# A change to a kernel

A Trainium2 kernel in raw Bass. Each change is traced through the code before it is run; then its result is given, and at the end why.

## The inputs

From the reference program:

~~~python
kernel_name = 'mk_adaln_d2_jaxref_r8_e52c53'
~~~

The reference program's inputs, by name, type and shape:

~~~text
L0_attn_hidden_states: float32 [2, 1024, 256]
L0_attn_W_qkvz: float32 [256, 12288]
L0_attn_W_ba: float32 [256, 64]
L0_attn_conv_w: float32 [8192, 4]
L0_attn_dt_bias: float32 [32]
L0_attn_A_log: float32 [32]
L0_attn_norm_weight: float32 [128]
L0_attn_W_out: float32 [4096, 256]
L0_ffn_W_up: float32 [256, 256]
L0_ffn_W_down: float32 [256, 256]
L0_ffn_W_gate: float32 [8, 256]
L0_ffn_W_expert: float32 [256, 256]
L0_c: float32 [2, 256]
L0_wmod: float32 [256, 1536]
L1_attn_Wq: float32 [256, 256]
L1_attn_bq: float32 [256]
L1_attn_Wk: float32 [256, 64]
L1_attn_bk: float32 [64]
L1_attn_Wv: float32 [256, 64]
L1_attn_bv: float32 [64]
L1_attn_Wo: float32 [256, 256]
L1_attn_bo: float32 [256]
L1_ffn_gate_w: float32 [256, 8]
L1_ffn_w_gate: float32 [8, 256, 176]
L1_ffn_w_up: float32 [8, 256, 176]
L1_ffn_w_down: float32 [8, 176, 256]
L1_c: float32 [2, 256]
L1_wmod: float32 [256, 1536]
~~~

## The kernel

This version passes the check below. Parts that the changes do not touch are left out, as marked.

~~~python
from contextlib import ExitStack
import numpy as np
import concourse.bass as bass
from concourse import mybir
F32 = mybir.dt.float32
BF16 = mybir.dt.bfloat16
I32 = mybir.dt.int32
U32 = mybir.dt.uint32
ALU = mybir.AluOpType
ACT = mybir.ActivationFunctionType
AX = mybir.AxisListType
P = 128
# ... lines 13 to 15 left out
T = 1024
CH = T // P
HK = 16
RATIO = 2
# ... lines 20 to 25 stand in the diff
EPS = 1e-6
def half(x, level, second):
    s = 1 << level
    return x.rearrange("p (q two s) -> p q two s", two=2, s=s)[:, :, int(second), :]
class Shared:
    pass
def wait_apart(eng, sh, s, value):
    eng.wait_ge(s, value)
    eng.sem_inc(sh.apart, 1)
def setup_phase(nc, A, sh, sem):
    with ExitStack() as ctx:
        def sb(name, shape, dt=F32):
            return ctx.enter_context(nc.sbuf_tensor(name, shape, dt))
# ... lines 39 to 46 left out
        loaded, c_e, c_s, c_r, mods, gates_ps, gates_sb, done, sgn = (
            sem(n) for n in ("set_loaded", "set_cexp", "set_csilu", "set_crep", "set_mods", "set_gps",
                             "set_gsb", "set_done", "set_sign"))
        block = ctx.enter_context(nc.Block())
        count = [0]
        @block.sync
        def _(sp):
            loads = [
# ... lines 55 to 66 stand in the diff
            act.activation(c_exp[:], c_t[:].rearrange("p l k b -> p (l k b)"), ACT.Exp, scale=-1.0).then_inc(c_e, 1)
        @block.tensor
        def _(pe):
            pe.wait_ge(loaded, n_loaded)
# ... lines 71 to 124 left out
def ln_phase(nc, A, sh, sem):
    with ExitStack() as ctx:
        def sb(name, shape, dt=F32):
            return ctx.enter_context(nc.sbuf_tensor(name, shape, dt))
# ... lines 129 to 143 left out
        (loaded, st, mv, veps, rs, nm, tr, ht, ba_mm, ba_sb, neg, vec, cum, ex) = (
            sem(n) for n in ("ln_loaded", "ln_st", "ln_mvs", "ln_veps", "ln_rs", "ln_nm", "ln_trs", "ln_ht",
                             "ln_bamm", "ln_basb", "gt_neg", "gt_vec", "gt_cum", "gt_exp"))
        h_out = [sem(f"ln_hout{b}") for b in range(B)]
        ident = sh.masks[:, 0:P]
# ... lines 149 to 161 left out
        def _(dve):
            with dve.Fori(0, CH) as c:
                for b in range(B):
                    n = c * B + b
                    xt = sh.x[:, bass.ds(c, 1), b, :]
# ... lines 167 to 169 left out
                for b in range(B):
                    n = c * B + b
                    xt = sh.x[:, bass.ds(c, 1), b, :]
# ... lines 173 to 198 left out
            for kh in range(HK):
                ins = dve.tensor_tensor(hbr(w1)[:, kh], ba[:, kh, :, :, 1, :].rearrange("p c b r -> p (c b) r"),
# ... lines 201 to 215 left out
            for kh in range(HK):
                ins = dve.scalar_tensor_tensor(hbr(g_flat[:])[:, kh], hbr(w0)[:, kh], -1.0,
# ... lines 218 to 277 left out
def delta_phase(nc, A, sh, sem):
    with ExitStack() as ctx:
        def sb(name, shape, dt=F32):
            return ctx.enter_context(nc.sbuf_tensor(name, shape, dt))
        raw = sb("raw", [P, 4, B, T + 3])
# ... lines 283 to 289 left out
        conv = sb("conv", [P, 4, B, P])
        qkv = [sb(f"qkv{p}", [P, 4, B, P]) for p in range(2)]
# ... lines 292 to 297 left out
        g_below = sb("g_below", [P, M, P])
        decay = sb("decay", [P, M, P])
        kkq = sb("kkq", [P, 2, B, P])
# ... lines 301 to 308 stand in the diff
        k_dec = [sb(f"k_dec{p}", [P, B, RATIO, P]) for p in range(2)]
        v_beta = sb("v_beta", [P, M, P])
        rhs = sb("rhs", [P, M, P])
        u = sb("u", [P, M, P])
        qs = sb("qs", [P, M, P])
# ... lines 314 to 323 left out
        bank = [ctx.enter_context(nc.psum_tensor(f"bank{k}", [P, 512], F32)) for k in range(8)]
        y = sh.y
        ident = sh.masks[:, 0:P]
        below = sh.masks[:, 3 * P + P:5 * P]
        upto = sh.masks[:, 3 * P:4 * P]
        kkq_mask = sh.masks[:, P:3 * P].rearrange("p (a n) -> p a n", a=2)
# ... lines 330 to 347 stand in the diff
            body(1, 1, True, True, True, False)
            with eng.Fori(0, (STEPS - 4) // 2) as j:
# ... lines 350 to 356 left out
        def _(sp):
# ... lines 358 to 370 left out
            def weights(kh, first):
                src = A["L0_attn_W_qkvz"].rearrange("(k p) n -> p k n", p=P)
# ... lines 373 to 375 left out
            def weights_z(kh, first):
                src = A["L0_attn_W_qkvz"].rearrange("(k p) n -> p k n", p=P)
# ... lines 378 to 380 left out
            def weights_out(kh, first):
                src = A["L0_attn_W_out"].rearrange("(h r e) n -> e h r n", e=P, r=RATIO)
# ... lines 383 to 391 left out
            with sp.Fori(1, HK) as kh:
# ... lines 393 to 395 left out
                weights_out(kh, False)
                with sp.Fori(0, CH // 2 - 1) as cc:
# ... lines 398 to 404 stand in the diff
            def project(i, p, ct):
                j = ct // 2
# ... lines 407 to 413 left out
                mm.then_inc(pe_proj, 1)
            def weights_count(i):
# ... lines 416 to 475 stand in the diff
                    pe.wait_ge(ld_const, 16)
                    for ct in range(4):
                        project(0, 0, ct)
                def keys_state():
                    if prev2:
                        pe.wait_ge(dve_s, i - 1)
# ... lines 482 to 487 left out
                    if cur:
                        pe.wait_ge(act_raw, 2 * i + 2)
                    for b in range(B):
                        mm = pe.matmul(bank[1][:, b * 256:(b + 1) * 256], qt(q, b), state[:, b].rearrange("p r e -> p (r e)"),
                                       start=True, stop=True)
                    mm.then_inc(pe_qs, 1)
# ... lines 494 to 501 stand in the diff
                    if not prev:
                        pe.wait_ge(ld_h[p], 16)
                    else:
                        pe.wait_ge(dve_zs, i)
# ... lines 506 to 530 left out
                def turn_decay():
                    pe.wait_ge(act_dec, i + 1)
                    pe.wait_ge(dve_kkq, i + 1)
                    for m in range(M):
                        mm = pe.transpose(bank[5][:, cols(m)], decay[:, m, :], ident)
                    mm.then_inc(pe_dt, 1)
                def turn_m():
                    pe.wait_ge(dve_m, i + 1)
                    if prev:
                        pe.wait_ge(dve_z_l, LATE * (i - 1) + 1)
# ... lines 541 to 553 stand in the diff
                        pe.wait_ge(act_u, i - 1)
                        pe.wait_ge(dve_y, i - 1)
                    elif prev:
                        pe.wait_ge(dve_v, i)
                    for m in range(M):
                        mm = pe.transpose(bank[3][:, cols(m)], qkv[p][:, 2 + m % RATIO, m // RATIO, :], ident)
                    mm.then_inc(pe_v, 1)
                def updates():
                    pe.wait_ge(dve_rhs, i)
                    pe.wait_ge(act_r_l, LATE * i)
                    if cur:
                        pe.wait_ge(dve_v, i + 1)
# ... lines 566 to 572 stand in the diff
                    pe.wait_ge(pl_kd, i)
                    if cur:
                        pe.wait_ge(act_k, i + 1)
                    for m in range(M):
                        mm = pe.matmul(bank[4][:, cols(m)], k_dec[q][:, m // RATIO, m % RATIO, :], u[:, m, :],
# ... lines 578 to 593 left out
                def project_output():
# ... lines 595 to 606 left out
                    mm.then_inc(pe_y, 1)
                def project_next(ct):
                    if ct == 0:
                        pe.wait_ge(*((dve_rhs, i) if prev else (act_raw, 1)))
                    if ct == 2:
                        pe.wait_ge(*((dve_qs, i) if prev else (act_raw, 2)))
# ... lines 613 to 670 stand in the diff
            def raw_copy(i, j):
                act.wait_ge(pe_proj, 4 * i + 2 * j + 2)
                c = i % CH
                for a in range(2):
                    mm = act.activation(raw[:, 2 * j + a, :, bass.ds(c * P + 3, P)],
                                        bank[j][:, a * 256:(a + 1) * 256].rearrange("p (b t) -> p b t", b=B), ACT.Copy)
                mm.then_inc(act_raw, 1)
            def conv_tanh(i, p, j):
# ... lines 679 to 698 stand in the diff
                    for j in range(2):
# ... lines 700 to 705 stand in the diff
                        act.wait_ge(pl_kd, i)
                    act.activation(k_norms[:], bank[4][:, 0:B * P + 2 * B], ACT.Copy).then_inc(act_k, 1)
                    act.wait_ge(pe_dd, i + 1)
                    act.activation(decay[:].rearrange("p m s -> p (m s)"), bank[7][:], ACT.Exp).then_inc(act_dec, 1)
# ... lines 710 to 743 stand in the diff
            def convolve(i, p, j, taps_now):
                c = i % CH
                if 0 in taps_now:
                    dve.wait_ge(act_raw, 2 * i + j + 1)
                    if j == 0:
                        dve.wait_ge(ld_taps[p], 16 * (i // 2 + 1))
                for tap in taps_now:
                    for a in range(2):
                        n = 8 * j + 2 * tap + a
                        src = raw[:, 2 * j + a, :, bass.ds(c * P + tap, P)]
                        dst = conv[:, 2 * j + a]
                        w = taps[p][:, 2 * j + a, tap:tap + 1]
                        if tap == 0:
                            dve.tensor_scalar(dst, src, w, None, ALU.mult).then_inc(dve_conv, 1)
                        else:
                            dve.wait_ge(dve_conv, 16 * i + n - 1)
                            dve.scalar_tensor_tensor(dst, src, w, dst, ALU.mult, ALU.add).then_inc(dve_conv, 1)
            def conv_silu(i, p, j):
                dve.wait_ge(act_conv, 2 * i + j + 1)
                f = lambda t: t[:, 2 * j:2 * j + 2].rearrange("p a b t -> p (a b t)")
                dve.scalar_tensor_tensor(f(qkv[p]), f(qkv[p]), 1.0, f(conv), ALU.add, ALU.mult).then_inc(dve_qkv, 1)
# ... lines 765 to 781 stand in the diff
                    dve.tensor_scalar(norm_w[:], norm_w[:], float(P) ** 0.5, None, ALU.mult)
                    dve.memset(y[:], 0.0).then_inc(dve_init, 1)
                    dve.wait_ge(dve_init, 1)
                    dve.sem_inc(dve_y, 1)
                    for j in range(2):
                        convolve(0, 0, j, range(4))
# ... lines 788 to 793 stand in the diff
                        mm = dve.scalar_tensor_tensor(rhs[:, m, :], bank[0][:, cols(m)],
# ... lines 795 to 801 stand in the diff
                    dve.tensor_tensor(qs[:], bank[1][:].rearrange("p (m e) -> p m e", m=M),
                                      qs_scale[q][:].rearrange("p b r -> p (b r)").unsqueeze(2).to_broadcast([P, M, P]),
                                      ALU.mult).then_inc(dve_qs, 1)
                if cur:
                    dve.wait_ge(pe_kkq, i + 1)
                    dve.tensor_tensor(kkq[:], bank[5][:].rearrange("p (a b s) -> p a b s", a=2, b=B),
                                      kkq_mask.unsqueeze(2).to_broadcast([P, 2, B, P]), ALU.mult).then_inc(dve_kkq, 1)
                    dve.wait_ge(act_dec, i + 1)
                    dve.wait_ge(dve_kkq, i + 1)
                    dve.wait_ge(pl_sc, 4 * i + 2)
                    for m in range(M):
# ... lines 813 to 849 stand in the diff
                        b, r = m // RATIO, m % RATIO
                        mm = dve.scalar_tensor_tensor(state[:, b, r, :], state[:, b, r, :], gate[q][:, 5, b, r:r + 1],
# ... lines 852 to 860 stand in the diff
                    for b in range(B):
# ... lines 862 to 873 stand in the diff
        def _(pool):
            def body(i, p, nxt, cur, prev, prev2):
                q = 1 - p
                def below_sums(n, r, first):
                    pool.wait_ge(ld_gate[r], 16 * (n // 2 + 1))
                    if not first:
                        pool.wait_ge(pe_dd, n)
                    pool.tensor_tensor(g_below[:], below.unsqueeze(1).to_broadcast([P, M, P]),
                                       gate[r][:, 1].rearrange("p b r -> p (b r)").unsqueeze(2).to_broadcast([P, M, P]),
                                       ALU.mult).then_inc(pl_g, 1)
                if cur:
                    pool.wait_ge(dve_qkv, 2 * i + 1)
                    if prev:
                        pool.wait_ge(pe_k, i)
# ... lines 888 to 893 stand in the diff
                    pool.tensor_tensor(rnorm[p][:].rearrange("p a b -> p (a b)"), norms,
                                       sh.pw[:, 2:3].to_broadcast([P, 4]), ALU.add).then_inc(pl_rn, 1)
                    pool.wait_ge(pl_rn, 2 * i + 1)
                    pool.tensor_tensor(rnorm[p][:].rearrange("p a b -> p (a b)"), rnorm[p][:].rearrange("p a b -> p (a b)"),
                                       sh.pw[:, 0:1].to_broadcast([P, 4]), ALU.pow).then_inc(pl_rn, 1)
                    pool.wait_ge(pl_rn, 2 * i + 2)
# ... lines 900 to 904 left out
                    pool.tensor_tensor(qs_scale[p][:], gate[p][:, 3], rq, ALU.mult).then_inc(pl_sc, 1)
                    pool.wait_ge(pl_sc, 4 * i + 3)
                    pool.tensor_tensor(ks_scale[p][:], gate[p][:, 2], beta_r2[p][:], ALU.mult).then_inc(pl_sc, 1)
                if prev2:
                    pool.wait_ge(dve_o, i - 1)
                    pool.wait_ge(dve_zs, i - 1)
                    if not isinstance(i, int) or i > 2:
                        pool.wait_ge(pl_x, i - 2)
# ... lines 913 to 925 stand in the diff
                    pool.tensor_tensor(o_rnorm[:], o_rnorm[:], sh.pw[:, 0:1].to_broadcast([P, M]), ALU.pow).then_inc(pl_on, 1)
                    pool.wait_ge(pl_on, 2 * i - 2)
                    pool.tensor_tensor(scaled[:], gated[:].rearrange("p (m e) -> p m e", m=M),
                                       o_rnorm[:].unsqueeze(2).to_broadcast([P, M, P]), ALU.mult).then_inc(pl_x, 1)
                if cur:
                    if prev2:
# ... lines 932 to 950 left out
        mm = pe.transpose(bank[:, k * P:(k + 1) * P], sh.normed[w][:, k * P:(k + 1) * P], sh.masks[:, 0:P])
    mm.then_inc(S.turn, 1)
def ln_modulate(dve, sh, w, n, bank, dst, layer, half_of_layer, b, S):
    dve.wait_ge(S.turn, n + 1)
    for k in range(KT):
        ins = dve.tensor_scalar(dst[:, k, :], bank[:, k * P:(k + 1) * P], sh.mod[:, layer, 3 * half_of_layer + 1, k, b:b + 1],
# ... lines 957 to 968 left out
def ffn0_phase(nc, A, sh, sem):
    with ExitStack() as ctx:
        def sb(name, shape, dt=F32):
            return ctx.enter_context(nc.sbuf_tensor(name, shape, dt))
# ... lines 973 to 996 left out
        bank = [[ctx.enter_context(nc.psum_tensor(f"f0_{n}{w}", [P, 512], F32)) for w in range(W)] for n in "ab"]
        neg, loaded, yg, x1, mm_up, relu, mm_down, lg, tops, ex, rt, sh_sb, moe, x2, mm_qkv, qk_sb, v_sb, split, stored, init = (
            sem("f0_" + n) for n in ("neg", "loaded", "yg", "x1", "mm_up", "relu", "mm_down", "lg", "tops", "ex", "rt", "shsb", "moe",
                                     "x2", "mm_qkv", "qk_sb", "v_sb", "split", "stored", "init"))
        SA, SB = LnSems(sem, "f0a"), LnSems(sem, "f0b")
        block = ctx.enter_context(nc.Block())
        tiles = [(w, w // B, w % B) for w in range(W)]
        def xt(c, b, t):
            return t[:, bass.ds(c, 1), b, :].rearrange("p a d -> p (a d)")
        @block.sync
        def _(sp):
# ... lines 1008 to 1013 left out
            for i in range(PARTS):
                for ct in range(3):
                    rows = P if ct < 2 else 64
# ... lines 1017 to 1019 left out
        def _(dve):
# ... lines 1021 to 1027 left out
            with dve.Fori(0, NT // W) as it:
# ... lines 1029 to 1091 left out
                for w, dc, b in tiles:
                    col = bass.ds((it * (W // B) + dc) * P + b * T, P)
                    for k in range(PARTS):
                        if k == 2:
                            dve.wait_ge(split, it * 5 * W + 4 * W + w + 1)
                        ins = dve.tensor_copy(parts[:, k, :, col], qk_hi[k][w][:])
# ... lines 1098 to 1180 left out
def attention_phase(nc, A, sh, sem):
    with ExitStack() as ctx:
        def sb(name, shape, dt=F32):
            return ctx.enter_context(nc.sbuf_tensor(name, shape, dt))
# ... lines 1185 to 1198 left out
        t_ps = ctx.enter_context(nc.psum_tensor("t_ps", [P, 512], F32))
# ... lines 1200 to 1205 left out
        ident = sh.masks[:, 0:P]
# ... lines 1207 to 1424 left out
def ffn1_phase(nc, A, sh, sem, out):
    with ExitStack() as ctx:
        def sb(name, shape, dt=F32):
            return ctx.enter_context(nc.sbuf_tensor(name, shape, dt))
# ... lines 1429 to 1451 left out
        bank = [ctx.enter_context(nc.psum_tensor(f"f1_b{k}", [P, 512], F32)) for k in range(8)]
        loaded, tr, at_sb, mm_o, ob, og, x3, mm_r, lg, tops, idxs, ng, ex, rt, cb, ct_ps, ct_sb = (
            sem("f1_" + n) for n in ("loaded", "tr", "at_sb", "mm_o", "ob", "og", "x3", "mm_r", "lg", "tops", "idxs", "ng", "ex",
                                     "rt", "cb", "ct_ps", "ct_sb"))
        mm_g, mm_u, mm_c, tanh, sl, ccp, prod, hd, mm_y, yg, x4, stored = (
            sem("f1_" + n) for n in ("mm_g", "mm_u", "mm_c", "tanh", "sl", "ccp", "prod", "hd", "mm_y", "yg", "x4", "stored"))
        S = LnSems(sem, "f1")
# ... lines 1459 to 1572 left out
        def _(dve):
            dve.wait_ge(loaded, 128)
            with dve.Fori(0, ITS) as it:
# ... lines 1576 to 1613 left out
                for w in range(W):
                    for j in range(2):
                        ins = dve.tensor_scalar(comb[:, j, w, :], iota[:], idx_f[:, w, j:j + 1], wt[:, 1 + j, w:w + 1],
# ... lines 1617 to 1640 left out
def build(nc, A, out):
    held = []
    def sem(name):
        held.append(nc.alloc_semaphore(name=name))
        return held[-1]
# ... lines 1646 to 1650 left out
    with ExitStack() as top:
        sh = Shared()
        def sb(name, shape, dt=F32):
            return top.enter_context(nc.sbuf_tensor(name, shape, dt))
        sh.apart = top.enter_context(nc.semaphore("apart"))
        sh.masks = sb("masks_sb", [P, 6 * P])
        sh.mod = sb("mod", [P, 2, 6, KT, B])
        sh.gate = sb("mod_gate", [P, 2, 2, B, DIM])
        sh.pw = sb("pw", [P, 4])
        sh.x = sb("x_res", [P, CH, B, DIM])
# ... lines 1661 to 1667 stand in the diff
            ln_phase(nc, A, sh, sem)
            phase_end()
            delta_phase(nc, A, sh, sem)
            phase_end()
        sh.stats = [sb(f"stats{w}", [P, 6]) for w in range(W)]
        sh.mean_var = [sb(f"mean_var{w}", [P, 2]) for w in range(W)]
        sh.rstd = [sb(f"rstd{w}", [P, 1]) for w in range(W)]
        sh.normed = [sb(f"normed{w}", [P, DIM]) for w in range(W)]
        sh.v_aug = sb("v_aug", [P, NT, NG, 32])
        ffn0_phase(nc, A, sh, sem)
        sh.att = sb("attended", [P, NT, DIM])
        attention_phase(nc, A, sh, sem)
        ffn1_phase(nc, A, sh, sem, out)
def layouts(inp):
# ... lines 1682 to 1691 left out
    rows = lambda m: m.reshape(KT, P, -1).transpose(1, 0, 2)
# ... lines 1693 to 1700 left out
    d["f1_wd"] = a["L1_ffn_w_down"].reshape(FT, P, DIM).transpose(1, 0, 2)
    d["f1_expand"] = np.repeat(np.eye(E8, dtype=np.float32), FF, axis=1)
    d["f1_iota"] = np.tile(np.arange(E8, dtype=np.float32), (P, 1))
    i = np.arange(P)
    le = (i[:, None] <= i[None, :]).astype(np.float32)
# ... lines 1706 to 1717 stand in the diff
    from concourse.bass_utils import run_bass_kernel_spmd
    nc = bacc.Bacc("TRN2", target_bir_lowering=False, num_devices=1)
    arrays = {"in_" + name: a for name, a in layouts(inputs).items()}
    A = {name[3:]: nc.dram_tensor(name, a.shape, mybir.dt.from_np(a.dtype), kind="ExternalInput").ap() for name, a in arrays.items()}
# ... lines 1722 to 1724 left out
~~~

## The check

Each version is built for the chip and then run in the instruction-level simulator with its race detector on. The run must end, and the outputs must be finite and agree with the reference within bounds. A version can fail by a data race, a semaphore race, a deadlock, NaN or inf, wrong values, a read of memory that it has not written, or a refusal by the build. The simulator fills memory that was never written with NaN and refuses most reads of bytes that still belong to an earlier tile. The race detector takes semaphore waits and drains, with what follows from them, as order. Queue order serves between TensorE's matmuls and transposes, except in the row-tile case below; on another engine it does not order a compute instruction's write after an earlier compute instruction's read, whatever the distance. It also counts as data races, when nothing orders them, two engines on one PSUM bank and 32-partition quadrant, reads included; two matmuls from different row tiles of one tiling mode into one bank and quadrant; and two Pool instructions in which different Q7 cores both read or both write the same 16 partitions, the cores being counted from each operand's start partition. A wait on an engine's compute instruction covers its earlier compute instructions. Most reads of SBUF or PSUM bytes last written under another tensor's name are refused, padding included.

## Change 1, to the kernel above

~~~diff
--- before.py
+++ after.py
@@ -20,6 +20,10 @@
 STEPS = HK * CH
 M = B * RATIO
 LEVELS = 7
+SB = 32
+NB = P // SB
+FULL = (0, 5, 6)
+COMPACT = (1, 2, 3, 4)
 WCOL = 768
 QKV = 512
 LN_EPS = 1e-5
@@ -55,12 +59,12 @@
                 (c_t[:, 0], A["c0"]), (c_t[:, 1], A["c1"]),
                 (wmod[:, 0], A["L0_wmod"].rearrange("(k p) n -> p k n", p=P)),
                 (wmod[:, 1], A["L1_wmod"].rearrange("(k p) n -> p k n", p=P)),
-                (sh.masks[:], A["masks"]), (sh.level_masks[:], A["level_masks"]),
+                (sh.masks[:], A["masks"]), (sh.level_masks[:], A["level_masks"]), (sh.block_masks[:], A["block_masks"]),
             ] + [(sh.x[:, :, b], A["L0_attn_hidden_states"][b].rearrange("(c p) d -> p c d", p=P)) for b in range(B)]
             for dst, src in loads:
                 sp.dma_start(dst, src).then_inc(loaded, 16)
                 count[0] += 16
-        n_loaded = 16 * 8
+        n_loaded = 16 * 9
         @block.scalar
         def _(act):
             act.wait_ge(loaded, n_loaded)
@@ -301,8 +305,12 @@
         m_neg = [sb(f"m_neg{p}", [P, M, P]) for p in range(2)]
         a_t = [sb(f"a_t{p}", [P, B, RATIO, P]) for p in range(2)]
         z_neg = [sb(f"z_neg{l}", [P, M * P]) for l in range(LEVELS)]
-        r_inv = [sb(f"r_inv{p}", [P, M * P]) for p in range(2)]
-        t_inv = [sb(f"t_inv{p}", [P, M * P]) for p in range(2)]
+        r_inv = sb("r_inv", [P, M * P])
+        t_inv = sb("t_inv", [P, M * P])
+        m_cmp = sb("m_cmp", [P, P])
+        r_blk = sb("r_blk", [P, M * P])
+        r_cmp = sb("r_cmp", [P, P])
+        t_cmp = sb("t_cmp", [P, P])
         k_norms = sb("k_norms", [P, B * P + 2 * B])
         k_tok = k_norms[:, 0:B * P].rearrange("p (b d) -> p b d", b=B)
         norms = k_norms[:, B * P:]
@@ -330,18 +338,18 @@
         ones = sh.masks[:, 5 * P:5 * P + 1]
         ld_const, ld_wqkv, ld_wz, ld_wout = (sem(n) for n in ("ld_const", "ld_wqkv", "ld_wz", "ld_wout"))
         ld_h, ld_taps, ld_gate = ([sem(f"{n}{p}") for p in range(2)] for n in ("ld_h", "ld_taps", "ld_gate"))
-        (pe_proj, pe_z, pe_kkq, pe_dd, pe_v, pe_k, pe_dt, pe_lev_e, pe_lev_l, pe_inv_e, pe_inv_l, pe_ks, pe_qs, pe_u,
-         pe_s, pe_o, pe_xt, pe_y) = (
-            sem("pe_" + n) for n in ("proj", "z", "kkq", "dd", "v", "k", "dt", "lev_e", "lev_l", "inv_e", "inv_l", "ks",
-                                     "qs", "u", "s", "o", "xt", "y"))
-        act_raw, act_conv, act_dec, act_k, act_t_e, act_t_l, act_r_e, act_r_l, act_u, act_z, act_xt = (
-            sem("act_" + n) for n in ("raw", "conv", "dec", "k", "t_e", "t_l", "r_e", "r_l", "u", "z", "xt"))
-        (dve_conv, dve_qkv, dve_kkq, dve_m, dve_v, dve_a, dve_z_e, dve_z_l, dve_rhs, dve_qs, dve_s, dve_o, dve_zs,
+        (pe_proj, pe_z, pe_kkq, pe_dd, pe_v, pe_k, pe_dt, pe_lev_e, pe_lev_l, pe_inv_e, pe_inv_l, pe_tr, pe_rt, pe_ks, pe_qs,
+         pe_u, pe_s, pe_o, pe_xt, pe_y) = (
+            sem("pe_" + n) for n in ("proj", "z", "kkq", "dd", "v", "k", "dt", "lev_e", "lev_l", "inv_e", "inv_l", "tr", "rt",
+                                     "ks", "qs", "u", "s", "o", "xt", "y"))
+        act_raw, act_conv, act_dec, act_k, act_mc, act_rc, act_rx, act_rt, act_t_l, act_r_l, act_u, act_z, act_xt = (
+            sem("act_" + n) for n in ("raw", "conv", "dec", "k", "mc", "rc", "rx", "rt", "t_l", "r_l", "u", "z", "xt"))
+        (dve_conv, dve_qkv, dve_kkq, dve_m, dve_v, dve_a, dve_z_e, dve_t, dve_z_l, dve_rhs, dve_qs, dve_s, dve_o, dve_zs,
          dve_red, dve_y, dve_init) = (
-            sem("dve_" + n) for n in ("conv", "qkv", "kkq", "m", "v", "a", "z_e", "z_l", "rhs", "qs", "s", "o", "zs",
+            sem("dve_" + n) for n in ("conv", "qkv", "kkq", "m", "v", "a", "z_e", "t", "z_l", "rhs", "qs", "s", "o", "zs",
                                       "red", "y", "init"))
         (pl_sq, pl_rn, pl_sc, pl_g, pl_r, pl_kd, pl_gt, pl_gsq, pl_on, pl_x) = (
-            sem(n) for n in ("pl_sq", "pl_rn", "pl_sc", "pl_g", "pl_r", "pl_kd", "pl_gt", "pl_gsq", "pl_on", "pl_x"))
+            sem("pl_" + n) for n in ("sq", "rn", "sc", "g", "r", "kd", "gt", "gsq", "on", "x"))
         block = ctx.enter_context(nc.Block())
         def turns(eng, body):
             body(0, 0, True, True, False, False)
@@ -398,7 +406,8 @@
                     chunk(kh * CH + cc * 2 + 1, kh, cc * 2 + 1, 1, False)
                     chunk(kh * CH + cc * 2 + 2, kh, cc * 2 + 2, 0, False)
                 chunk(kh * CH + CH - 1, kh, CH - 1, 1, False)
-        EARLY, LATE = 4, LEVELS - 4
+        EARLY, LATE = 5, 2
+        GROWN = len(COMPACT)
         cols = lambda m: slice(m * P, (m + 1) * P)
         @block.tensor
         def _(pe):
@@ -416,60 +425,66 @@
                 return 16 * (i // CH + 1)
             def body(i, p, nxt, cur, prev, prev2):
                 q = 1 - p
-                def level(l, n, done):
-                    src = z_neg[0] if l == 1 else r_inv[n]
+                def level_block(l):
+                    if l == 1:
+                        pe.wait_ge(dve_z_e, EARLY * i + 1)
+                        pe.wait_ge(act_mc, i + 1)
+                    else:
+                        pe.wait_ge(act_rx, GROWN * i + l - 1)
+                    pe.wait_ge(dve_t, GROWN * i + l)
+                    src = z_neg[0] if l == 1 else r_blk
                     for m in range(M):
-                        mm = pe.matmul(bank[6][:, m * 64:(m + 1) * 64], m_neg[n][:, m, :],
+                        mm = pe.matmul(bank[6][SB * m:SB * (m + 1), 0:P], m_cmp[:, SB * m:SB * (m + 1)], src[:, cols(m)], start=True, stop=True)
+                    mm.then_inc(pe_lev_e, 1)
+                def grow_block(l):
+                    pe.wait_ge(dve_t, GROWN * i + l)
+                    pe.wait_ge(dve_z_e, EARLY * i + l + 1)
+                    if l == 1:
+                        pe.wait_ge(*((act_r_l, LATE * i) if prev else (act_dec, i + 1)))
+                    for b in range(NB):
+                        mm = pe.matmul(bank[7][SB * b:SB * (b + 1), 0:P], t_cmp[:, SB * b:SB * (b + 1)],
+                                       z_neg[l][:, b * P:(b + 1) * P], start=True, stop=True)
+                    mm.then_inc(pe_inv_e, 1)
+                def turn_r_blocks(l):
+                    pe.wait_ge(act_rc, GROWN * i + l + 1)
+                    if l == 0 and prev:
+                        pe.wait_ge(dve_z_l, LATE * i)
+                    pe.transpose(bank[6][:, P:2 * P], r_cmp[:], ident).then_inc(pe_tr, 1)
+                def turn_r():
+                    pe.wait_ge(act_rx, GROWN * i)
+                    for m in range(M):
+                        mm = pe.transpose(bank[7][:, cols(m)], r_blk[:, cols(m)], ident)
+                    mm.then_inc(pe_rt, 1)
+                def level_late(l):
+                    if l == 5:
+                        src = r_blk
+                        pe.wait_ge(dve_z_e, EARLY * i)
+                    else:
+                        src = r_inv
+                        pe.wait_ge(act_r_l, LATE * (i - 1) + 1)
+                        pe.wait_ge(pl_r, i)
+                        if cur:
+                            pe.wait_ge(dve_z_e, EARLY * i + 1)
+                    for m in range(M):
+                        mm = pe.matmul(bank[6][:, m * 64:(m + 1) * 64], m_neg[q][:, m, :],
                                        half(src[:, cols(m)], l, True), start=True, stop=True)
-                    mm.then_inc(done, 1)
-                def grow(l, n, done):
+                    mm.then_inc(pe_lev_l, 1)
+                def grow_late(l):
+                    pe.wait_ge(dve_z_l, LATE * (i - 1) + l - EARLY + 1)
+                    if l == 5:
+                        pe.wait_ge(act_rt, i)
+                        if cur:
+                            pe.wait_ge(act_dec, i + 1)
+                    else:
+                        pe.wait_ge(act_t_l, i)
                     for m in range(M):
-                        mm = pe.matmul(bank[7][:, m * 64:(m + 1) * 64], t_inv[n][:, cols(m)],
+                        mm = pe.matmul(bank[7][:, m * 64:(m + 1) * 64], t_inv[:, cols(m)],
                                        half(z_neg[l][:, cols(m)], l, True), start=True, stop=True)
                     if l < LEVELS - 1:
                         for m in range(M):
                             mm = pe.matmul(bank[7][:, 256 + m * 64:256 + (m + 1) * 64], z_neg[l][:, cols(m)],
-                                           half(t_inv[n][:, cols(m)], l, False), start=True, stop=True)
-                    mm.then_inc(done, 1)
-                def level_early(l):
-                    pe.wait_ge(dve_z_e, EARLY * i + l)
-                    if l > 1:
-                        pe.wait_ge(act_r_e, (EARLY - 1) * i + l - 1)
-                    if l == 2:
-                        pe.wait_ge(pl_r, i + 1)
-                    if prev and l < EARLY - 1:
-                        pe.wait_ge(dve_z_l, LATE * (i - 1) + l + 1)
-                    level(l, p, pe_lev_e)
-                def grow_early(l):
-                    pe.wait_ge(act_t_e, EARLY * i + l)
-                    pe.wait_ge(dve_z_e, EARLY * i + l + 1)
-                    if prev and l == 1:
-                        pe.wait_ge(act_t_l, (LATE - 1) * i)
-                    if prev and l == 2:
-                        pe.wait_ge(act_r_l, LATE * i)
-                    grow(l, p, pe_inv_e)
-                def level_late(l):
-                    k = l - EARLY
-                    if k == 0:
-                        pe.wait_ge(act_r_e, (EARLY - 1) * i)
-                        pe.wait_ge(dve_z_e, EARLY * i)
-                    else:
-                        pe.wait_ge(act_r_l, LATE * (i - 1) + k)
-                        if cur:
-                            pe.wait_ge(dve_z_e, EARLY * i + k)
-                    level(l, q, pe_lev_l)
-                def grow_late(l):
-                    k = l - EARLY
-                    pe.wait_ge(dve_z_l, LATE * (i - 1) + k + 1)
-                    if k == 0:
-                        pe.wait_ge(act_t_e, EARLY * i)
-                        if cur:
-                            pe.wait_ge(act_dec, i + 1)
-                    else:
-                        pe.wait_ge(act_t_l, (LATE - 1) * (i - 1) + k)
-                        if cur:
-                            pe.wait_ge(act_t_e, EARLY * i + k)
-                    grow(l, q, pe_inv_l)
+                                           half(t_inv[:, cols(m)], l, False), start=True, stop=True)
+                    mm.then_inc(pe_inv_l, 1)
                 kt = lambda pp, b: qkv[pp][:, 1, b, :]
                 qt = lambda pp, b: qkv[pp][:, 0, b, :]
                 if not prev and not prev2:
@@ -494,8 +509,7 @@
                 def exponents():
                     pe.wait_ge(pl_g, i + 1)
                     if prev:
-                        pe.wait_ge(act_t_e, EARLY * i)
-                        pe.wait_ge(act_r_e, (EARLY - 1) * i)
+                        pe.wait_ge(act_rt, i)
                     pe.matmul(bank[7][:], upto, g_below[:].rearrange("p m s -> p (m s)"), start=True, stop=True).then_inc(pe_dd, 1)
                 def project_z():
                     pe.wait_ge(ld_wz, weights_count(i))
@@ -541,13 +555,6 @@
                     for m in range(M):
                         mm = pe.transpose(bank[6][:, cols(m)], m_neg[p][:, m, :], ident)
                     mm.then_inc(pe_lev_e, 1)
-                def turn_blocks():
-                    pe.wait_ge(dve_z_e, EARLY * i + 1)
-                    if prev:
-                        pe.wait_ge(act_t_l, (LATE - 1) * (i - 1) + 1)
-                    for m in range(M):
-                        mm = pe.transpose(bank[7][:, cols(m)], z_neg[0][:, cols(m)], ident)
-                    mm.then_inc(pe_inv_e, 1)
                 def turn_v():
                     pe.wait_ge(dve_qkv, 2 * i + 2)
                     if prev2:
@@ -566,7 +573,7 @@
                     else:
                         pe.wait_ge(dve_y, i - 1)
                     for m in range(M):
-                        mm = pe.matmul(bank[3][:, cols(m)], r_inv[q][:, cols(m)], rhs[:, m, :], start=True, stop=True)
+                        mm = pe.matmul(bank[3][:, cols(m)], r_inv[:, cols(m)], rhs[:, m, :], start=True, stop=True)
                     mm.then_inc(pe_u, 1)
                 def state_update():
                     pe.wait_ge(act_u, i)
@@ -613,58 +620,60 @@
                     project(i + 1, q, ct)
                 if prev:
                     keys_state()
-                    level_late(4)
+                    turn_r()
+                    level_late(5)
                 if cur:
                     keys_tokens()
                     keys_keys()
                     exponents()
                     project_z()
                 if prev:
-                    grow_late(4)
-                if cur:
+                    grow_late(5)
+                if cur:
+                    turn_m()
                     turn_decay()
-                    turn_m()
                 if nxt:
                     project_next(0)
                 if prev:
-                    level_late(5)
-                if cur:
-                    turn_blocks()
+                    level_late(6)
                 if nxt:
                     project_next(1)
                 if prev:
-                    grow_late(5)
-                if cur:
-                    level_early(1)
+                    grow_late(6)
+                if cur:
+                    turn_r_blocks(0)
+                    turn_v()
+                    level_block(1)
                 if nxt:
                     project_next(2)
                 if prev:
-                    level_late(6)
-                if cur:
-                    grow_early(1)
-                    turn_v()
-                if prev:
-                    grow_late(6)
-                if cur:
-                    level_early(2)
+                    updates()
+                if cur:
+                    grow_block(1)
                 if nxt:
                     project_next(3)
-                if prev:
-                    updates()
-                if cur:
-                    grow_early(2)
+                if cur:
+                    turn_r_blocks(1)
+                    level_block(2)
                 if prev:
                     state_update()
+                if cur:
+                    grow_block(2)
                 if prev2:
                     turn_output()
                 if cur:
-                    level_early(3)
+                    turn_r_blocks(2)
+                    level_block(3)
                 if prev:
                     attend()
+                if cur:
+                    grow_block(3)
                 if prev2:
                     project_output()
                 if cur:
-                    grow_early(3)
+                    turn_r_blocks(3)
+                    level_block(4)
+                    grow_block(4)
             turns(pe, body)
         @block.scalar
         def _(act):
@@ -679,20 +688,30 @@
                 act.wait_ge(dve_conv, 16 * i + 8 * j + 8)
                 act.activation(qkv[p][:, 2 * j:2 * j + 2].rearrange("p a b t -> p (a b t)"),
                                conv[:, 2 * j:2 * j + 2].rearrange("p a b t -> p (a b t)"), ACT.Tanh, scale=0.5).then_inc(act_conv, 1)
-            def inverse(l, n, r_done, t_done):
-                act.activation(half(r_inv[n][:], l, True), bank[7][:, 0:256].rearrange("p (q s) -> p q s", s=1 << l),
-                               ACT.Copy).then_inc(r_done, 1)
-                if l < LEVELS - 1:
-                    act.activation(half(t_inv[n][:], l, False), bank[7][:, 256:512].rearrange("p (q s) -> p q s", s=1 << l),
-                                   ACT.Copy).then_inc(t_done, 1)
             def body(i, p, nxt, cur, prev, prev2):
                 q = 1 - p
-                def early(l):
-                    act.wait_ge(pe_inv_e, EARLY * i + l + 1)
-                    inverse(l, p, act_r_e, act_t_e)
+                def compact(src, dst, done):
+                    for b in range(NB):
+                        rows = slice(SB * b, SB * (b + 1))
+                        whole = src[rows] if len(src.shape) == 3 else src[rows].rearrange("p (m n) -> p m n", m=M)
+                        ins = act.activation(dst[rows].rearrange("p (m c) -> p m c", m=M), whole[:, :, rows], ACT.Copy)
+                    ins.then_inc(done, 1)
+                def grown(l):
+                    act.wait_ge(pe_inv_e, GROWN * i + l)
+                    if l < GROWN:
+                        act.activation(r_cmp[:], bank[7][:, 0:P], ACT.Copy).then_inc(act_rc, 1)
+                    for b in range(NB):
+                        rows = slice(SB * b, SB * (b + 1))
+                        ins = act.activation(r_blk[rows].rearrange("p (m n) -> p m n", m=M)[:, :, rows],
+                                             bank[7][rows, 0:P].rearrange("p (m c) -> p m c", m=M), ACT.Copy)
+                    ins.then_inc(act_rx, 1)
                 def late(l):
                     act.wait_ge(pe_inv_l, LATE * (i - 1) + l - EARLY + 1)
-                    inverse(l, q, act_r_l, act_t_l)
+                    act.activation(half(r_inv[:], l, True), bank[7][:, 0:256].rearrange("p (q s) -> p q s", s=1 << l),
+                                   ACT.Copy).then_inc(act_r_l, 1)
+                    if l < LEVELS - 1:
+                        act.activation(half(t_inv[:], l, False), bank[7][:, 256:512].rearrange("p (q s) -> p q s", s=1 << l),
+                                       ACT.Copy).then_inc(act_t_l, 1)
                 if not prev and not prev2:
                     act.wait_ge(ld_const, 16)
                     act.wait_ge(dve_init, 1)
@@ -700,6 +719,9 @@
                         raw_copy(0, j)
                     conv_tanh(0, 0, 0)
                     conv_tanh(0, 0, 1)
+                if prev:
+                    act.wait_ge(pe_rt, i)
+                    act.activation(t_inv[:], bank[7][:], ACT.Copy).then_inc(act_rt, 1)
                 if cur:
                     act.wait_ge(pe_k, i + 1)
                     if prev:
@@ -710,34 +732,35 @@
                     act.wait_ge(pe_z, i + 1)
                     act.activation(z_tanh[:], bank[2][:], ACT.Tanh, scale=0.5).then_inc(act_z, 1)
                 if prev:
-                    late(4)
-                if cur:
-                    act.wait_ge(pe_inv_e, EARLY * i + 1)
-                    act.activation(t_inv[p][:], bank[7][:], ACT.Copy).then_inc(act_t_e, 1)
+                    late(5)
+                if cur:
+                    act.wait_ge(dve_m, i + 1)
+                    compact(m_neg[p], m_cmp, act_mc)
+                    act.wait_ge(dve_z_e, EARLY * i + 1)
+                    compact(z_neg[0], r_cmp, act_rc)
                 if nxt:
                     raw_copy(i + 1, 0)
                 if prev:
-                    late(5)
-                if cur:
-                    early(1)
-                if prev:
                     late(6)
+                    act.wait_ge(pe_u, i)
+                    act.activation(u[:].rearrange("p m e -> p (m e)"), bank[3][:], ACT.Copy).then_inc(act_u, 1)
+                if cur:
+                    grown(1)
                 if nxt:
                     raw_copy(i + 1, 1)
-                if prev:
-                    act.wait_ge(pe_u, i)
-                    act.activation(u[:].rearrange("p m e -> p (m e)"), bank[3][:], ACT.Copy).then_inc(act_u, 1)
-                if cur:
-                    early(2)
+                if cur:
+                    grown(2)
                 if nxt:
                     conv_tanh(i + 1, q, 0)
                 if prev2:
                     act.wait_ge(pe_xt, i - 1)
                     act.activation(o_t[:].rearrange("p m t -> p (m t)"), bank[2][:], ACT.Copy, scale=norm_w[:]).then_inc(act_xt, 1)
+                if cur:
+                    grown(3)
                 if nxt:
                     conv_tanh(i + 1, q, 1)
                 if cur:
-                    early(3)
+                    grown(4)
             turns(act, body)
         @block.vector
         def _(dve):
@@ -765,17 +788,25 @@
             def join(l, produced, count, done):
                 wait_apart(dve, sh, produced, count)
                 src = half(bank[6][:], 0, True) if l == 0 else bank[6][:, 0:256].rearrange("p (q s) -> p q s", s=1 << l)
-                dve.copy_predicated(half(z_neg[l][:], l, True), sh.level_masks[:, l].rearrange("p (q s) -> p q s", s=1 << l),
+                dve.copy_predicated(half(z_neg[l][:], l, True), sh.level_masks[:, FULL.index(l)].rearrange("p (q s) -> p q s", s=1 << l),
                                     src).then_inc(done, 1)
             def body(i, p, nxt, cur, prev, prev2):
                 q = 1 - p
-                def join_early(l):
-                    join(l, pe_lev_e, EARLY * i + l + 1, dve_z_e)
+                def join_block(l):
+                    wait_apart(dve, sh, pe_lev_e, EARLY * i + l + 1)
+                    dve.copy_predicated(z_neg[l][:].rearrange("p (b m c) -> p b m c", b=NB, m=M),
+                                        sh.block_masks[:, l - 1].rearrange("p (m c) -> p m c", m=M).unsqueeze(1).to_broadcast([P, NB, M, SB]),
+                                        bank[6][:, 0:P].rearrange("p (b c) -> p b c", b=NB).unsqueeze(2).to_broadcast([P, NB, M, SB])
+                                        ).then_inc(dve_z_e, 1)
+                def blocks_t(l):
+                    dve.wait_ge(pe_tr, GROWN * i + l + 1)
+                    dve.tensor_copy(t_cmp[:], bank[6][:, P:2 * P]).then_inc(dve_t, 1)
                 def join_late(l):
                     join(l, pe_lev_l, LATE * (i - 1) + l - EARLY + 1, dve_z_l)
                 if not prev and not prev2:
                     dve.memset(raw[:, :, :, 0:3], 0.0)
                     dve.memset(state[:], 0.0)
+                    dve.memset(r_blk[:], 0.0)
                     for l in range(LEVELS):
                         dve.tensor_copy(z_neg[l][:].rearrange("p (m n) -> p m n", m=M), ident.unsqueeze(1).to_broadcast([P, M, P]))
                     dve.wait_ge(ld_const, 16)
@@ -788,6 +819,7 @@
                     for j in range(2):
                         conv_silu(0, 0, j)
                 if prev:
+                    dve.wait_ge(pl_sc, 4 * i)
                     dve.wait_ge(pe_ks, i)
                     dve.wait_ge(dve_v, i)
                     for m in range(M):
@@ -795,7 +827,7 @@
                                                       ks_scale[q][:, m // RATIO, m % RATIO:m % RATIO + 1], v_beta[:, m, :],
                                                       ALU.mult, ALU.add)
                     mm.then_inc(dve_rhs, 1)
-                    join_late(4)
+                    join_late(5)
                     if prev2:
                         dve.wait_ge(dve_o, i - 1)
                     dve.wait_ge(pe_qs, i)
@@ -813,37 +845,35 @@
                         mm = dve.scalar_tensor_tensor(m_neg[p][:, m, :], decay[:, m, :], beta_r2[p][:, m // RATIO, m % RATIO:m % RATIO + 1],
                                                       kkq[:, 0, m // RATIO, :], ALU.mult, ALU.mult)
                     mm.then_inc(dve_m, 1)
-                    join_early(0)
+                    join(0, pe_lev_e, EARLY * i + 1, dve_z_e)
                     dve.wait_ge(pe_dt, i + 1)
                     dve.tensor_tensor(a_t[p][:], bank[5][:].rearrange("p (b r t) -> p b r t", b=B, r=RATIO),
                                       kkq[:, 1].unsqueeze(2).to_broadcast([P, B, RATIO, P]), ALU.mult).then_inc(dve_a, 1)
-                if prev:
-                    join_late(5)
-                if cur:
                     if prev2:
                         dve.wait_ge(pl_gt, i - 1)
                     dve.wait_ge(act_z, i + 1)
                     dve.scalar_tensor_tensor(z_silu[p][:], z_tanh[:], 1.0, bank[2][:], ALU.add, ALU.mult).then_inc(dve_zs, 1)
-                if nxt:
-                    convolve(i + 1, q, 0, range(2))
-                if cur:
-                    join_early(1)
                 if prev2:
                     dve.wait_ge(pl_gsq, i - 1)
                     dve.tensor_reduce(o_norm[:], gated_sq[:], AX.X, ALU.add).then_inc(dve_red, 1)
                 if prev:
                     join_late(6)
                 if nxt:
-                    convolve(i + 1, q, 0, range(2, 4))
-                if cur:
+                    convolve(i + 1, q, 0, range(2))
+                if cur:
+                    blocks_t(0)
                     dve.wait_ge(pe_v, i + 1)
                     dve.tensor_tensor(v_beta[:], bank[3][:].rearrange("p (m e) -> p m e", m=M),
                                       beta_r[p][:].rearrange("p b r -> p (b r)").unsqueeze(2).to_broadcast([P, M, P]),
                                       ALU.mult).then_inc(dve_v, 1)
-                    join_early(2)
+                    join_block(1)
                 if nxt:
-                    convolve(i + 1, q, 1, range(2))
-                    conv_silu(i + 1, q, 0)
+                    convolve(i + 1, q, 0, range(2, 4))
+                if cur:
+                    blocks_t(1)
+                    join_block(2)
+                if nxt:
+                    convolve(i + 1, q, 1, range(1))
                 if prev:
                     dve.wait_ge(pe_s, i)
                     for m in range(M):
@@ -852,9 +882,13 @@
                                                       bank[4][:, cols(m)], ALU.mult, ALU.add)
                     mm.then_inc(dve_s, 1)
                 if cur:
-                    join_early(3)
+                    blocks_t(2)
                 if nxt:
-                    convolve(i + 1, q, 1, range(2, 4))
+                    conv_silu(i + 1, q, 0)
+                if cur:
+                    join_block(3)
+                if nxt:
+                    convolve(i + 1, q, 1, range(1, 4))
                 if prev:
                     dve.wait_ge(pe_o, i)
                     dve.wait_ge(dve_qs, i)
@@ -862,12 +896,15 @@
                         mm = dve.scalar_tensor_tensor(o[:, b * RATIO:(b + 1) * RATIO, :], bank[5][:, b * 256:(b + 1) * 256].rearrange("p (r e) -> p r e", r=RATIO),
                                                       rnorm[q][:, 0, b:b + 1], qs[:, b * RATIO:(b + 1) * RATIO, :], ALU.mult, ALU.add)
                     mm.then_inc(dve_o, 1)
+                if cur:
+                    blocks_t(3)
+                    join_block(4)
+                if nxt:
+                    conv_silu(i + 1, q, 1)
                 if prev2:
                     dve.wait_ge(pe_y, i - 1)
                     yt = y[:, bass.ds((i - 2) % CH, 1)].rearrange("p c b d -> p (c b d)")
                     dve.tensor_tensor(yt, bank[3][:], yt, ALU.add).then_inc(dve_y, 1)
-                if nxt:
-                    conv_silu(i + 1, q, 1)
             turns(dve, body)
             dve.wait_ge(dve_y, STEPS + 1)
         @block.gpsimd
@@ -888,6 +925,13 @@
                     pool.tensor_tensor(squares[:].rearrange("p a b t -> p (a b t)"), qkv[p][:, 0:2].rearrange("p a b t -> p (a b t)"),
                                        qkv[p][:, 0:2].rearrange("p a b t -> p (a b t)"), ALU.mult).then_inc(pl_sq, 1)
                     below_sums(i, p, not prev)
+                if prev:
+                    pool.wait_ge(act_rx, GROWN * i)
+                    if prev2:
+                        pool.wait_ge(pe_u, i - 1)
+                    pool.tensor_tensor(half(r_inv[:], 5, False), half(r_blk[:], 5, False),
+                                       sh.masks[:, 5 * P:5 * P + SB].unsqueeze(1).to_broadcast([P, 2 * M, SB]), ALU.mult).then_inc(pl_r, 1)
+                if cur:
                     pool.wait_ge(act_k, i + 1)
                     if prev2:
                         pool.wait_ge(dve_o, i - 1)
@@ -913,13 +957,6 @@
                     pool.tensor_tensor(gated[:], o[:].rearrange("p m e -> p (m e)"), z_silu[p][:], ALU.mult).then_inc(pl_gt, 1)
                     pool.wait_ge(pl_gt, i - 1)
                     pool.tensor_tensor(gated_sq[:].rearrange("p m e -> p (m e)"), gated[:], gated[:], ALU.mult).then_inc(pl_gsq, 1)
-                if cur:
-                    pool.wait_ge(dve_z_e, EARLY * i + 1)
-                    if prev2:
-                        pool.wait_ge(pe_u, i - 1)
-                    z0 = half(z_neg[0][:], 1, False)
-                    pool.tensor_tensor(half(r_inv[p][:], 1, False), z0, sh.masks[:, 5 * P:6 * P].unsqueeze(2).to_broadcast([P, P, 2]), ALU.mult).then_inc(pl_r, 1)
-                if prev2:
                     pool.wait_ge(dve_red, i - 1)
                     pool.tensor_tensor(o_rnorm[:], o_norm[:], sh.pw[:, 3:4].to_broadcast([P, M]), ALU.add).then_inc(pl_on, 1)
                     pool.wait_ge(pl_on, 2 * i - 3)
@@ -1661,7 +1698,8 @@
         sh.scratch = nc.dram_tensor("qk_rows", (PARTS, 2 * P + 64, B * T), BF16, kind="Internal").ap()
         sh.y = sb("y_res", [P, CH, B, DIM])
         with ExitStack() as first:
-            sh.level_masks = first.enter_context(nc.sbuf_tensor("level_masks_sb", [P, LEVELS, 256], I32))
+            sh.level_masks = first.enter_context(nc.sbuf_tensor("level_masks_sb", [P, len(FULL), 256], I32))
+            sh.block_masks = first.enter_context(nc.sbuf_tensor("block_masks_sb", [P, len(COMPACT), P], I32))
             setup_phase(nc, A, sh, sem)
             sh.h = first.enter_context(nc.sbuf_tensor("h_res", [P, KT, CH * B * P], F32))
             sh.gates = first.enter_context(nc.sbuf_tensor("gates_sb", [P, STEPS, 6, M], F32))
@@ -1706,12 +1744,17 @@
     sl = (i[:, None] > i[None, :]).astype(np.float32)
     d["masks"] = np.concatenate([np.eye(P, dtype=np.float32), -2 * sl, le * np.float32(P ** -0.5), le, sl,
                                  np.ones((P, P), np.float32)], 1)
-    lm = np.zeros((P, LEVELS, M, 64), np.int32)
-    for l in range(LEVELS):
+    lm = np.zeros((P, len(FULL), M, 64), np.int32)
+    for n, l in enumerate(FULL):
         s = 1 << l
         cols = np.array([c for c in range(P) if (c // s) % 2])
-        lm[:, l] = ((i[:, None] // (2 * s) == cols[None, :] // (2 * s)) & ((i[:, None] // s) % 2 == 0))[:, None, :]
-    d["level_masks"] = lm.reshape(P, LEVELS, 256)
+        lm[:, n] = ((i[:, None] // (2 * s) == cols[None, :] // (2 * s)) & ((i[:, None] // s) % 2 == 0))[:, None, :]
+    d["level_masks"] = lm.reshape(P, len(FULL), 256)
+    bm = np.zeros((P, len(COMPACT), P), np.int32)
+    for n, l in enumerate(COMPACT):
+        s = 1 << l
+        bm[:, n] = ((i[:, None] // (2 * s) == i[None, :] // (2 * s)) & ((i[:, None] // s) % 2 == 0) & ((i[None, :] // s) % 2 == 1))
+    d["block_masks"] = bm
     return {k: np.ascontiguousarray(v) for k, v in d.items()}
 def kernel(**inputs):
     import concourse.bacc as bacc
~~~

### Trace

1. The hunks in order.
- Constants: SB=32, NB=4, FULL=(0,5,6), COMPACT=(1,2,3,4).
- Setup: a ninth load, `block_masks`; `n_loaded = 16 * 9`.
- SBUF tiles: `r_inv` and `t_inv` become single; `m_cmp`, `r_blk`, `r_cmp`, `t_cmp` are new.
- Semaphores: `act_t_e`, `act_r_e` go; `pe_tr`, `pe_rt`, `act_mc`, `act_rc`, `act_rx`, `act_rt`, `dve_t` come.
- PE: EARLY=5, LATE=2, GROWN=4; `level_block`, `grow_block`, `turn_r_blocks`, `turn_r` on banks 6 and 7; new body order.
- ACT: `compact`, `grown`, `late`, the `t_inv` copy.
- DVE: `join_block`, `blocks_t`, the `r_blk` memset, an added `pl_sc` wait, moved convolutions.
- Pool: the `r_inv` copy moves to chunk i-1; two blocks merge.
- Masks: `level_masks` shrinks to 3 levels, `block_masks` is [P,4,128].

2. Loads and space. Two c, two wmod, three masks and B=2 x slices give 9, so 144 matches. The inverse tiles go from 8192 to 7680 bytes a partition and the masks from 7168 to 5120. Space falls.

3. Does the compact algebra hold? `m_cmp` holds, at rows of block b, columns (m,c), the diagonal block b of matrix m. `level_block` puts M^T·R for matrix m on partitions 32m.., columns (b,c'). `join_block` views `z_neg[l]` as (b m c), takes bank 6 broadcast over m, and the mask keeps only columns in the row's own 2s group. Since 2s is at most 32, only the matching m survives. `z_neg[l]` starts as four identities, correct in this layout too. `t_cmp` is the transpose of `r_cmp`, so it holds R^T at (m,c''),(b,c). `grow_block` then gives R·Z on partitions 32b.., columns (m,c'), which is the layout `grown` reads. The algebra is right.

4. Late levels. `r_blk` is block diagonal with zeros from `dve.memset(r_blk[:], 0.0)`; ACT's first write follows `act.wait_ge(dve_init, 1)`, whose increment comes after the memset. `turn_r` yields its transpose for `t_inv`. Pool writes columns 0-31 and 64-95 of each `r_inv` matrix; `late(5)` writes the other two bands, and `late(6)` overwrites 64-127. Every column is written before `updates` reads it. Pool shapes are [P,8,32] throughout.

5. Counts. Per chunk: `pe_lev_e` 1+4=5, `dve_z_e` 1+4=5, `pe_inv_e` 4, `pe_tr` 4, `dve_t` 4, `act_rc` 1+3=4, `act_rx` 4, `act_mc` 1. Late: `pe_lev_l`, `dve_z_l`, `pe_inv_l`, `act_r_l` 2, `act_t_l` 1. At i=1, `updates` waits `act_r_l` at 2 and `grow_late(6)` waits `act_t_l` at 1: both are met in that trip. At i=60, `turn_r` waits 240, reached by chunk 59's `grown(4)`. At i=STEPS, `pl_r` reaches 128, as `level_late(6)` needs.

6. Bank 6, where DVE reads and PE writes. `turn_m` waits `dve_z_l` for join 5. `level_late(6)` waits `dve_z_e, EARLY * i + 1`. `turn_r_blocks(0)` waits `dve_z_l, LATE * i`; at i=0 it follows `act_rc`, which ACT gives after join 0. `level_block(l)` waits `dve_t, GROWN * i + l`, so the copy out of columns 128-255 is finished. `turn_r_blocks(l)` follows `grow_block(l)`, which waited for `join_block(l)`. The next trip's `level_late(5)` waits `dve_z_e, EARLY * i`. No access is left open.

7. Bank 7, where ACT reads. `exponents` waits `act_rt`; `grow_late(5)` waits `act_dec`; `grow_late(6)` waits `act_t_l`, the second of the two late copies, which covers the first. `grow_block(1)` waits `act_r_l, LATE * i`. Does `grow_block(2)` overwrite while ACT copies into `r_blk`? `level_block(2)` ahead of it waits `act_rx, GROWN * i + l - 1`, counted on the last of the four copies. Closed.

8. Single buffers across chunks. ACT's `grown(1)` rewrites `r_blk` while Pool may still read it: ACT waits `pe_inv_e`, and that matmul stands behind `level_late(6)` with `pe.wait_ge(pl_r, i)`. Pool's write to `r_inv` waits `pe_u, i - 1`, and that matmul had waited for the old `act_r_l`. `t_inv` is rewritten after `pe_rt`, which follows the former `grow_late(6)` on PE. `r_cmp` and `m_cmp` are rewritten after ACT saw `pe_inv_e` at 4i, past `turn_r_blocks(3)` and `level_block(4)`. `t_cmp` is rewritten after `pe_tr`, past `grow_block(l)`. Each one holds.

9. Does the new order cycle? PE up to `grow_late(5)` needs DVE `join_late(5)`, ACT decay and Pool `below_sums`, none of which waits later work. `level_block(1)` needs `blocks_t(0)`; DVE has a convolution before it, needing `raw_copy(i+1,0)`, which needs projections 0 and 1, earlier on PE. ACT stands at `pe_u` before `grown(1)`; PE issues `updates` before `grow_block(1)`, and its `dve_v` comes from a step before `join_block(1)`. `raw_copy(i+1,1)` needs projection 3, placed after `grow_block(1)`, while `turn_r_blocks(1)` needs `grown(1)`, earlier on ACT. `grown(3)` stands behind the `pe_xt` wait; `turn_output` precedes `level_block(3)`. `conv_tanh(…,1)` needs DVE taps placed after `join_block(3)`, and `grown(3)` is ahead of it. No cycle shows.

10. Removed waits. Pool loses `dve_z_e`; the later Pool writes keep `dve_o, i - 1`, whose `pe_o` covers `turn_output` and `state_update` of the former trip. DVE's first taps of j=1 overwrite `conv` after a same-engine read by `conv_silu`; `pe_v`, waited before, stands behind `dve_qkv, 2 * i + 2`. The read of `ks_scale` has its own `pl_sc, 4 * i`. Lines 932 to 950 and the load waits are left out; nothing is claimed of them.

11. Operand legality. Output partitions 0, 32, 64, 96 with 32 columns and full K form column tiles; the Trainium skill's TensorE page says that the output's start partition is the column tile, and its PSUM page lets column tiles share a bank. All have the same row tile, so the row-tile clash does not arise. `copy_predicated` has one PSUM input and three free dims; the Trainium skill does not state that instruction's dim limit, though `tensor_tensor` here takes three. ACT bands match partitions on both sides.

12. Weighing: no fault was met. The riskiest new access is `grow_block` into bank 7 while ACT still evacuates it, closed by the `act_rx` wait in `level_block`. The remaining doubt is the builder's view of the broadcast `copy_predicated`, and unseen waits. The forecast is a pass.

Verdict before the run: it passes the check (chance of passing: 82 in 100).

### Result

The version passed the check.

## Why change 1 passed

A near version failed with a data race:

~~~text
RaceCondition: Serialization hazard (Pool instruction with Q7 core 2 reading SBUF partitions 32-47 then Pool instruction with Q7 core 0 reading SBUF partitions 32-47): the earlier instruction is Pool instruction #52 and engine Pool is only synchronized with Pool instructions through #51 when the current instruction issues; two Q7 cores both reading, or both writing, the same 16 SBUF partitions at the same time can corrupt data and hang the Pool engine (seen on trn2 hardware). Make the Pool engine wait for the earlier instruction's completion before it issues the current one.
Earlier instruction:
[cut]
~~~

From that version to this one (the hunks that bear on the fault; 3 others are left out):

~~~diff
--- before.py
+++ after.py
@@ -429,5 +429,5 @@
                     if l == 1:
                         pe.wait_ge(dve_z_e, EARLY * i + 1)
-                        pe.wait_ge(pl_mc, i + 1)
+                        pe.wait_ge(act_mc, i + 1)
                     else:
                         pe.wait_ge(act_rx, GROWN * i + l - 1)
@@ -691,10 +691,10 @@
             def body(i, p, nxt, cur, prev, prev2):
                 q = 1 - p
-                def compact(src):
+                def compact(src, dst, done):
                     for b in range(NB):
                         rows = slice(SB * b, SB * (b + 1))
-                        ins = act.activation(r_cmp[rows].rearrange("p (m c) -> p m c", m=M),
-                                             src[rows].rearrange("p (m n) -> p m n", m=M)[:, :, rows], ACT.Copy)
-                    ins.then_inc(act_rc, 1)
+                        whole = src[rows] if len(src.shape) == 3 else src[rows].rearrange("p (m n) -> p m n", m=M)
+                        ins = act.activation(dst[rows].rearrange("p (m c) -> p m c", m=M), whole[:, :, rows], ACT.Copy)
+                    ins.then_inc(done, 1)
                 def grown(l):
                     act.wait_ge(pe_inv_e, GROWN * i + l)
@@ -735,6 +735,8 @@
                     late(5)
                 if cur:
+                    act.wait_ge(dve_m, i + 1)
+                    compact(m_neg[p], m_cmp, act_mc)
                     act.wait_ge(dve_z_e, EARLY * i + 1)
-                    compact(z_neg[0])
+                    compact(z_neg[0], r_cmp, act_rc)
                 if nxt:
                     raw_copy(i + 1, 0)
@@ -818,4 +820,5 @@
                         conv_silu(0, 0, j)
                 if prev:
+                    dve.wait_ge(pl_sc, 4 * i)
                     dve.wait_ge(pe_ks, i)
                     dve.wait_ge(dve_v, i)
@@ -953,14 +956,4 @@
                         pool.wait_ge(pl_x, i - 2)
                     pool.tensor_tensor(gated[:], o[:].rearrange("p m e -> p (m e)"), z_silu[p][:], ALU.mult).then_inc(pl_gt, 1)
-                if cur:
-                    pool.wait_ge(dve_m, i + 1)
-                    if prev:
-                        pool.wait_ge(pe_lev_e, EARLY * i)
-                    for b in range(NB):
-                        rows = slice(SB * b, SB * (b + 1))
-                        ins = pool.tensor_tensor(m_cmp[rows], m_neg[p][rows, :, rows],
-                                                 sh.masks[rows, 5 * P:6 * P].rearrange("p (m c) -> p m c", m=M), ALU.mult)
-                    ins.then_inc(pl_mc, 1)
-                if prev2:
                     pool.wait_ge(pl_gt, i - 1)
                     pool.tensor_tensor(gated_sq[:].rearrange("p m e -> p (m e)"), gated[:], gated[:], ALU.mult).then_inc(pl_gsq, 1)
~~~

The easiest place to break was the compaction of `m_neg[p]` into `m_cmp`, done in four 32-partition bands. In the passing version `compact(m_neg[p], m_cmp, act_mc)` runs on ScalarE, after `act.wait_ge(dve_m, i + 1)`, and PE reads it after `pe.wait_ge(act_mc, i + 1)`. The printed Pool operands of this phase start at partition 0, so a given core always serves the same partitions.

The near version did it on Pool with `m_neg[p][rows, :, rows]`. For b=1 the operands start at partition 32, so core 0 reads 32-47, which core 2 reads in a full-height instruction. That is the message's pair. The band is likely b=1. The earlier instruction is likely the `ks_scale` multiply: Pool had waited `pl_sc, 4 * i + 3` before it, and nothing printed made Pool wait for its own increment before the bands.

The deciding rule comes from the message and the check: two Q7 cores must not both read, or both write, the same 16 partitions unordered, cores being counted from the operand's start. The Trainium skill's GPSIMD page adds that consecutive Pool instructions are no barrier between cores.

Removing the Pool step also removed `pl_mc`, which had followed `ks_scale`; `dve.wait_ge(pl_sc, 4 * i)` now orders that read directly.

The trace in hindsight. The forecast was right. Steps 6 and 7 close the bank 6 and bank 7 reuse, step 8 the single buffers, and step 10 names the `pl_sc` wait for `ks_scale`.

The trace never tested Q7 core overlap, the danger that the near run shows. Step 11 records the bands on ACT, "ACT bands match partitions on both sides", and step 4 that Pool's `r_inv` copy is [P,8,32], but neither draws the consequence.

The pass settles, for this check, the doubt about the broadcast `copy_predicated` in steps 11 and 12, and the left-out waits in step 10. The chip was not run.

To carry over. When a change splits work into partition bands, check which engine runs them: on Pool, count the cores from each operand's start partition and look for a completion wait after the preceding full-height Pool instruction.
